# A change to a kernel

A Trainium2 kernel in raw Bass. Each change is traced through the code before it is run; then its result is given, and at the end why.

## The inputs

From the reference program:

~~~python
kernel_name = 'mk_gnn_resnorm_d4_gnn_r32_2a4489'
~~~

The reference program's inputs, by name, type and shape:

~~~text
x: float32 [3125, 64]
src: int32 [103125]
dst: int32 [103125]
edge_attr_64: float32 [103125, 64]
edge_type_8: int32 [103125]
edge_weight1: float32 [103125, 1]
L0_gnn_weight: float32 [8, 64, 64]
L0_gnn_h_bias: float32 [64]
L0_gnn_loop_weight: float32 [64, 64]
L1_gnn_W: float32 [64, 64]
L1_gnn_b: float32 [64]
L1_gnn_gamma: float32 [64]
L1_gnn_beta: float32 [64]
L3_gnn_W1: float32 [64, 64]
L3_gnn_b1: float32 [64]
L3_gnn_W2: float32 [64, 64]
L3_gnn_b2: float32 [64]
L3_gnn_linear_coef: float32 [64, 1]
~~~

## The kernel

This version passes the check below. Parts that the changes do not touch are left out, as marked.

~~~python
import concourse.bass as bass
from concourse import mybir
N = 3125
F = 64
E = 103125
R = 8
P = 128
NT = -(-N // P)
TAIL = N - (NT - 1) * P
J = 15
BE = P * J
NB = -(-E // BE)
assert NB % 2 == 0
LAST = E - BE
REPEATED = ((NB - 1) * BE - LAST) // J
assert REPEATED * J == (NB - 1) * BE - LAST
LOOKED_UP = [0, 1, 2]
WINDOW = 128
W1 = F + 1
BANK_TILES = [(0, 7), (7, 14), (14, 21), (21, NT)]
PAIRS = [(0, 1, 2), (3, 4, 5), (6, 7)]
TRIO = 3
TRIOS = J // TRIO
assert TRIOS % 2 == 1
SLOT_ROWS = NT + 1
EPS = 1e-5
STAGE_TILES = 3
STAGES = -(-NT // STAGE_TILES)
F32 = mybir.dt.float32
BF16 = mybir.dt.bfloat16
I32 = mybir.dt.int32
ALU = mybir.AluOpType
ACT = mybir.ActivationFunctionType
AX = mybir.AxisListType.X
GNN0, GNN1, GNN2, GNN3 = range(4)
def build(nc, A, out):
    def sb(name, shape, dt=F32):
        return nc.alloc_sbuf_tensor(name, list(shape), dt)
    def sem(name):
        return nc.alloc_semaphore(name)
    table = [nc.dram_tensor("table_typed", (N * R, F), F32, kind="Internal").ap(),
             nc.dram_tensor("table_gcn", (N, F), F32, kind="Internal").ap(),
             nc.dram_tensor("table_sym", (N, F), F32, kind="Internal").ap(),
             nc.dram_tensor("table_attn", (N, F), F32, kind="Internal").ap()]
    table_parts = nc.dram_tensor("table_parts", ((NT + 1) * P, 3 * F), BF16,
                                 kind="Internal").ap()
    scattered = [[nc.dram_tensor(f"scattered{g}_{k}", (P * SLOT_ROWS, W1), F32, kind="Internal").ap()
                  for k in range(TRIO)] for g in range(2)]
    ends = nc.dram_tensor("ends", (4, NB, BE), BF16, kind="Internal").ap()
    iota_row = sb("iota_row", [P, P])
    iota_tile = sb("iota_tile", [P, NT])
    node_no = sb("node_no", [P, NT])
    row_no = sb("row_no", [P, 1])
    ident = sb("ident", [P, P])
    ones = sb("ones", [P, P])
# ... lines 56 to 85 left out
    tmp = sb("tmp", [P, NT, F])
    agg = scratch[:, NT * F:].rearrange("p (t f) -> p t f", f=W1)
    x_parts = scratch[:, 0:NT * 3 * F // 2].bitcast(BF16).rearrange("p (t k f) -> p t k f", k=3, f=F)
# ... lines 89 to 106 left out
    rows = [sb(f"rows{s}", [P, J, W1]) for s in range(2)]
# ... lines 108 to 113 left out
    take_src = sb("take_src", [4, P], BF16)
    take_dst = sb("take_dst", [4, P], BF16)
    before = sb("before", [P, P])
# ... lines 117 to 132 left out
    xT = shared[0:F + 1, 0:NT * P]
    stage = [a[:, :, :].rearrange("p t f -> p (t f)")[:, 0:STAGE_TILES * R * F] for a in (tmp, agg, seed, xc, spread[1])]
    dst_hot = [halves[0][:, s * J * P // 2:(s + 1) * J * P // 2].bitcast(BF16).rearrange("p (j e) -> p j e", e=P)
               for s in range(2)]
    far_x = [halves[0][:, s * J * F:(s + 1) * J * F].rearrange("p (j f) -> p j f", f=F) for s in range(2)]
    parts = [a[:, 0:3 * J * W1 // 2 + 1].bitcast(BF16)[:, 0:3 * J * W1].rearrange("p (k j f) -> p k j f", k=3, f=W1)
             for a in (halves[1], seed[:, :, :].rearrange("p t f -> p (t f)"))]
    src_same = [h[:, 0:J * P // 2].bitcast(BF16).rearrange("p (j e) -> p j e", e=P) for h in whole]
    same = [h.rearrange("p (j e) -> p j e", e=P) for h in halves]
    src_hot = [shared[:, s * J * P // 2:(s + 1) * J * P // 2].bitcast(BF16).rearrange("p (j e) -> p j e", e=P)
               for s in range(2)]
    lookup = [halves[1 - c][:, 0:NT * P // 2].bitcast(BF16).rearrange("p (t e) -> p t e", e=P) for c in range(2)]
    src_tile = [sb(f"src_tile{s}", [P, J, NT], BF16) for s in range(2)]
    sums = [nc.alloc_psum_tensor(f"sums{g}", [P, 512], F32) for g in range(4)]
    bank_t = nc.alloc_psum_tensor("bank_t", [P, 512], F32)
    bank_h = nc.alloc_psum_tensor("bank_h", [P, 512], F32)
    wide = [nc.alloc_psum_tensor(f"wide{g}", [P, 512], F32) for g in range(2)]
    part = [bank_t[:, 384:384 + W1], bank_h[:, 384:384 + W1]]
    chunk_src = [wide[1 - c][:, 0:P] for c in range(2)]
    found = [wide[1 - c][:, 256:256 + 3 * F] for c in range(2)]
    degs = wide[0][:, 0:NT]
    src_in, dst_in, x_in, wts_in, w_in = sem("src_in"), sem("dst_in"), sem("x_in"), sem("wts_in"), sem("w_in")
    consts = sem("consts")
    zeroed = sem("zeroed")
    dve_step = sem("dve_step")
    first_cast = sem("first_cast")
    first_bc = sem("first_bc")
    any_sum = sem("any_sum")
    any_col_ready = sem("any_col_ready")
    flag_ready = sem("flag_ready")
    idx0_ready = sem("idx0_ready")
    x_ready = sem("x_ready")
    tr_done = sem("tr_done")
    tr_copied = sem("tr_copied")
    prod_done = sem("prod_done")
    prod_used = sem("prod_used")
    stage_out = [sem(f"stage_out{g}") for g in range(len(stage))]
    types_in = sem("types_in")
    bias_ready = sem("bias_ready")
    seed_ready = sem("seed_ready")
    table_ready = sem("table_ready")
    table_out = sem("table_out")
    out_done = sem("out_done")
    src_hot_ready = sem("src_hot_ready")
    src_hot_used = sem("src_hot_used")
    src_cast = sem("src_cast")
    lookup_ready = sem("lookup_ready")
    rows_found = sem("rows_found")
    rows_put = sem("rows_put")
    root_in, root_done = sem("root_in"), sem("root_done")
    gelu_in, gelu_done = sem("gelu_in"), sem("gelu_done")
    ends_loaded = sem("ends_loaded")
    ends_cast = sem("ends_cast")
    ends_out = sem("ends_out")
    cleared = sem("cleared")
    landed = [sem("landed0"), sem("landed1")]
    scatter_ready = sem("scatter_ready")
    pool_seen = sem("pool_seen")
    hi_ready, mid_ready = sem("hi_ready"), sem("mid_ready")
    rest_ready = sem("rest_ready")
    parts_ready = sem("parts_ready")
    parts_out = sem("parts_out")
    final_in = [sem(f"final_in{k}") for k in range(TRIO)]
    class Sems:
        def __init__(self, way):
            self.rows_in = [sem(f"{way}_rows_in{s}") for s in range(2)]
            self.idx_staged = sem(f"{way}_idx_staged")
            self.ends_in = [sem(f"{way}_ends_in{s}") for s in range(2)]
            self.broadcast = sem(f"{way}_broadcast")
            self.compared = sem(f"{way}_compared")
    class SumSems(Sems):
        def __init__(self, way):
            super().__init__(way)
            self.main_done = sem(f"{way}_main_done")
            self.hot_ready = sem(f"{way}_hot_ready")
            self.spread_ready = sem(f"{way}_spread_ready")
            self.merged = sem(f"{way}_merged")
            self.mask_done = sem(f"{way}_mask_done")
# ... lines 211 to 234 left out
    SLOTS = 2
    FAR_SLOTS = 2 * J
    def bank_of(banks, s, n, S):
        return banks[(s * casts_of(S) + n) % 2]
    def casts_of(S):
        return TRIOS if S is near or not S.windowed else 2 * TRIOS
# ... lines 241 to 243 left out
    def edges(a):
        return a[0:(NB - 1) * BE].rearrange("(b p j) -> p b j", p=P, j=J)
    def gathered(layer):
        return J - LOOKED_UP[layer]
    def index_of(layer):
        return typed_i if layer == GNN0 else src_i
    def blocks(eng, body, peel):
        if peel:
            with eng.Fori(0, NB // 2 - 1) as i:
                body(i, False)
            body(NB // 2 - 1, True)
        else:
            with eng.Fori(0, NB // 2) as i:
                body(i, False)
    def attend_way(eng, run):
        count = eng.value_load(any_i[0:1, 0:1], min_val=0, max_val=NB * BE)
        with eng.If(count > 0):
            attend.windowed = False
            run(attend)
        with eng.Else():
            attend.windowed = True
            run(attend)
    def far_way(eng, run):
        count = eng.value_load(any_i[0:1, 0:1], min_val=0, max_val=NB * BE)
        with eng.If(count > 0):
            run()
    with nc.Block() as block:
        @block.sync
        def _(sp):
# ... lines 273 to 293 left out
            def ends_load(i, last):
                for s in range(2):
                    sp.wait_ge(near.broadcast, TRIOS * (2 * i + s) + TRIOS)
                    sp.dma_start(ends_row[s][:, :], ends[:, bass.ds(2 * i + s, 1), :].rearrange("r b e -> r (b e)"))\
                      .then_inc(near.ends_in[s], 16)
            blocks(sp, ends_load, False)
            def attributes(v, s, start):
                sp.dma_start(ea[s][:, :], A["edge_attr_64"][bass.ds(start, BE), :]
                             .rearrange("(p j) f -> p (j f)", j=J)).then_inc(attend.ea_in[s], 16)
            def block_ends(v, s):
                sp.dma_start(ends_row[s][:, :], ends[:, bass.ds(v, 1), :].rearrange("r b e -> r (b e)"))\
                  .then_inc(attend.ends_in[s], 16)
            def window(v, s):
                first_node = sp.value_load(win_i[0:1, bass.ds(v, 1)], min_val=0, max_val=N - 1)
                sp.dma_start(win_x[s][:, :], table_parts[bass.ds(first_node, P), :]).then_inc(attend.win_in[s], 16)
            def store_table(layer, source):
                sp.dma_start(table[layer][0:(NT - 1) * P, :].rearrange("(t p) f -> p t f", p=P),
                             source[:, 0:NT - 1, 0:F]).then_inc(table_out, 16)
                sp.dma_start(table[layer][(NT - 1) * P:N, :], source[0:TAIL, NT - 1, 0:F]).then_inc(table_out, 16)
            for s in range(2):
                attributes(s, s, s * BE)
            sp.wait_ge(near.broadcast, TRIOS * (NB + SLOTS))
            for layer in (GNN1, GNN2):
                sp.wait_ge(table_ready, layer)
                store_table(layer, seed)
                def lookup_ends(i, last):
                    for s in range(2):
                        v = 2 * i + s
                        sp.wait_ge(src_cast, (layer - 1) * NB + v + 1)
                        sp.dma_start(ends_row[s][:, :], ends[:, bass.ds(v, 1), :].rearrange("r b e -> r (b e)"))\
                          .then_inc(near.ends_in[s], 16)
                blocks(sp, lookup_ends, False)
            sp.wait_ge(src_cast, 2 * NB + SLOTS)
            for s in range(2):
                block_ends(s, s)
            sp.wait_ge(parts_ready, 1)
            sp.dma_start(table_parts[0:(NT - 1) * P, :].rearrange("(t p) f -> p t f", p=P),
                         x_parts[:, 0:NT - 1, :, :].rearrange("p t k f -> p t (k f)")).then_inc(parts_out, 16)
            for t in (NT - 1, NT):
                sp.dma_start(table_parts[t * P:(t + 1) * P, :],
                             x_parts[:, NT - 1, :, :].rearrange("p k f -> p (k f)")).then_inc(parts_out, 16)
            def block_loads(S):
                def load(v, s, start):
                    sp.wait_ge(S.unit_done, 3 * v + 3)
                    attributes(v, s, start)
                    sp.wait_ge(S.broadcast, casts_of(S) * v + casts_of(S))
                    block_ends(v, s)
                    if S.windowed:
                        window(v, s)
# ... lines 343 to 366 left out
        def _(pool):
            pool.iota(iota_row[:, :], pattern=[[1, P]], base=0, channel_multiplier=0,
                      allow_small_or_imprecise_dtypes=True).then_inc(consts, 1)
            pool.iota(iota_tile[:, :], pattern=[[1, NT]], base=0, channel_multiplier=0,
                      allow_small_or_imprecise_dtypes=True).then_inc(consts, 1)
            pool.iota(row_no[:, :], pattern=[[0, 1]], base=0, channel_multiplier=1,
                      allow_small_or_imprecise_dtypes=True).then_inc(consts, 1)
            def gathers(layer, S, v0):
                def body(i, last):
                    for s in range(2):
                        v = 2 * i + s
                        if S is near:
                            pool.wait_ge(S.idx_staged, v0 + v + 1)
                            pool.sem_inc(pool_seen, 1)
                        else:
                            pool.wait_ge(S.merged, (v0 + v) * J + J)
                            pool.tensor_copy(idx[:, s, :], index_of(layer)[:, bass.ds(v * J, J)]).then_inc(S.idx_staged, 1)
                            pool.wait_ge(S.idx_staged, 1)
                            pool.sem_clear(S.idx_staged)
                        for j in range(gathered(layer) if S is near else J):
                            pool.indirect_dma_start(
                                out=rows[s][:, j, 0:F], out_offset=None, in_=table[layer][:, :],
                                in_offset=bass.IndirectOffsetOnAxis(ap=idx[:, s, j:j + 1], axis=0),
                            ).then_inc(S.rows_in[s], 16)
# ... lines 391 to 409 left out
            for layer in range(3):
# ... lines 411 to 416 left out
                if layer == GNN0:
                    pool.wait_ge(flag_ready, 1)
                pool.wait_ge(near.main_done, SLOTS + (layer + 1) * NB)
                far_way(pool, lambda: gathers(layer, far, layer * NB))
            def scatters(S):
                def fetch(s, v):
                    if S.windowed:
                        return
                    pool.tensor_copy(far_idx[:, s, :], dst_i[:, bass.ds(v * J, J)]).then_inc(S.idx_staged, 1)
                    pool.wait_ge(S.idx_staged, 1)
                    pool.sem_clear(S.idx_staged)
                    for j in range(J):
                        pool.indirect_dma_start(
                            out=far_x[s][:, j, :], out_offset=None, in_=table[GNN3][:, :],
                            in_offset=bass.IndirectOffsetOnAxis(ap=far_idx[:, s, j:j + 1], axis=0)).then_inc(S.rows_in[s], 16)
                def body(i, last):
                    for s in range(2):
                        v = 2 * i + s
                        for q in range(TRIOS):
                            n = s * TRIOS + q
                            pool.wait_ge(S.seen_copied, v * TRIOS + q + 1 + SLOTS)
                            pool.sem_inc(pool_seen, 1)
                            if q == 0 and not last:
                                fetch(s, v + 2)
                            pool.wait_ge(landed[n % 2], i * (16 * TRIO * TRIOS) + 16 * TRIO * (n // 2 + 1))
                            pool.sem_inc(pool_seen, 1)
                            if q == 1:
                                pool.sem_inc(S.blocks_in, 1)
                            for k in range(TRIO):
                                j = q * TRIO + k
                                pool.indirect_dma_start(
                                    out=scattered[n % 2][k][:, :],
                                    out_offset=bass.IndirectOffsetOnAxis(ap=idx[:, s, j:j + 1], axis=0),
                                    in_=rows[s][:, j, :], in_offset=None, compute_op=ALU.add).then_inc(landed[n % 2], 16)
                pool.sem_inc(S.blocks_in, 1)
                if not S.windowed:
# ... lines 453 to 459 left out
        def _(act):
# ... lines 461 to 467 left out
            act.dma_start(coef[:, :], A["L3_gnn_linear_coef"].rearrange("f o -> (f o)").partition_broadcast(P))\
               .then_inc(wts_in, 16)
            for h in range(2):
                q = slice(h * F, (h + 1) * F)
                act.dma_start(mlp1[q, q], A["L3_gnn_W1"]).then_inc(wts_in, 16)
                act.dma_start(mlp2[q, q], A["L3_gnn_W2"]).then_inc(wts_in, 16)
                act.dma_start(mlp_b1[q, :], A["L3_gnn_b1"].rearrange("(f o) -> f o", o=1)).then_inc(wts_in, 16)
            def copy_transposed(base):
                for g in range(-(-NT // 4)):
                    n = min(4, NT - 4 * g) * P
                    act.wait_ge(tr_done, base + g + 1)
                    act.activation(xT[0:F, 4 * g * P:4 * g * P + n], (bank_t, bank_h)[g % 2][0:F, 0:n], ACT.Copy)\
                       .then_inc(tr_copied, 1)
            roots = [0]
            def root(a):
                roots[0] += 1
                act.wait_ge(root_in, roots[0])
                act.activation(a[:, :], a[:, :], ACT.Sqrt).then_inc(root_done, 1)
            def stage_idx(layer):
                def body(i, last):
                    for s in range(2):
                        v = 2 * i + s
                        act.wait_ge(near.main_done, layer * NB + v + 1)
                        act.activation(idx[:, s, :], index_of(layer)[:, bass.ds(v * J, J)], ACT.Copy).then_inc(near.idx_staged, 1)
                blocks(act, body, False)
            def transposed(v, u):
                n = len(PAIRS[u]) * P
                act.wait_ge(attend.t_ready, 3 * v + u + 1)
                act.activation(eaT[u][:, 0:n], bank_t[:, 0:n], ACT.Copy).then_inc(attend.t_copied, 1)
            def hidden(v, u):
                n = len(PAIRS[u]) * P
                act.wait_ge(attend.h_ready, 3 * v + u + 1)
                act.wait_ge(attend.unit_done, 3 * v + u + 4)
                act.activation(hidT[u][:, 0:n], bank_h[:, 0:n], ACT.Tanh, bias=mlp_b1[:, 0:1])\
                   .then_inc(attend.hid_ready, 1)
            copy_transposed(0)
            for t in range(NT):
                g = t // STAGE_TILES
                act.wait_ge(prod_done, t + 1)
                if t % STAGE_TILES == 0 and g >= len(stage):
                    act.wait_ge(stage_out[g % len(stage)], 16 * (g // len(stage)))
                act.activation(stage[g % len(stage)][:, t % STAGE_TILES * R * F:(t % STAGE_TILES + 1) * R * F],
                               wide[t % 2][:, :], ACT.Copy).then_inc(prod_used, 1)
# ... lines 511 to 517 left out
            act.wait_ge(gelu_in, 1)
            act.activation(xc[:, :, :], tmp[:, :, :], ACT.Gelu).then_inc(gelu_done, 1)
            root(stat2)
            root(stat)
# ... lines 522 to 531 left out
                def weighted_part(v, s, k):
                    act.wait_ge(S.part_ready, 2 * v + k + 1)
                    act.activation(parts[s][:, k, :, :], weighted[:, :, :], ACT.Copy).then_inc(S.part_cast, 1)
                def body(i, last):
                    for s in range(2):
                        v = 2 * i + s
                        ahead = not (last and s == 1)
                        act.wait_ge(S.logit_ready, v + 1)
                        act.activation(attn[:, s, :], logit[:, s, :], ACT.Exp).then_inc(S.attn_ready, 1)
                        if ahead:
                            transposed(v + 1, 1)
                        weighted_part(v, s, 0)
                        if ahead:
                            hidden(v + 1, 1)
                            transposed(v + 1, 2)
                        weighted_part(v, s, 1)
                        if ahead:
                            hidden(v + 1, 2)
                        if not last:
                            transposed(v + 2, 0)
                        act.wait_ge(S.blocks_in, v + 1)
                        act.activation(idx[:, s, :], scat_i[:, bass.ds(v * J, J)], ACT.Copy)
                        for q in range(TRIOS):
                            act.wait_ge(S.seen, v * TRIOS + q + 1)
                            act.activation(rows[s][:, q * TRIO:(q + 1) * TRIO, :],
                                           sums[2 + (s + q) % 2][:, 0:TRIO * W1].rearrange("p (j f) -> p j f", f=W1),
                                           ACT.Copy).then_inc(S.seen_copied, 1)
                        if not last:
                            hidden(v + 2, 0)
                blocks(act, body, True)
            act.wait_ge(table_ready, GNN3)
            act.activation(x_parts[:, :, 0, :], x[:, :, :], ACT.Copy).then_inc(hi_ready, 1)
            act.wait_ge(rest_ready, 1)
            act.activation(x_parts[:, :, 1, :], tmp[:, :, :], ACT.Copy).then_inc(mid_ready, 1)
            act.wait_ge(flag_ready, 1)
            attend_way(act, mlp)
            root(stat2)
        @block.tensor
        def _(pe):
# ... lines 571 to 577 left out
            def transpose_nodes(base):
                for g in range(-(-NT // 4)):
                    if g >= 2:
                        pe.wait_ge(tr_copied, base + g - 1)
                    for k in range(min(4, NT - 4 * g)):
                        last = pe.transpose((bank_t, bank_h)[g % 2][0:F, k * P:(k + 1) * P], x[:, 4 * g + k, :], ident[:, :])
                    last.then_inc(tr_done, 1)
            def start_sums(lhsT):
                for g, (t0, t1) in enumerate(BANK_TILES):
                    for t in range(t0, t1):
                        lhs, rhs = lhsT(t)
                        pe.matmul(sums[g][:, (t - t0) * W1:(t - t0 + 1) * W1], lhs, rhs,
                                  start=(t == t0), stop=True, skip_group_check=True)
            def merge(slot, done):
                for g, (t0, t1) in enumerate(BANK_TILES):
                    last = pe.matmul(sums[g][:, 0:(t1 - t0) * W1], spread_hot[:, slot, :],
                                     spread[slot][:, t0:t1, :].rearrange("p t f -> p (t f)"),
                                     start=False, stop=True, skip_group_check=True)
                last.then_inc(done, 1)
            def unit_transpose(S, v, k, s, u):
                if u == 0:
                    pe.wait_ge(S.ea_in[s], 16 * (k + 1))
                pe.wait_ge(S.t_copied, 3 * v + u + 1)
                for c, q in enumerate(PAIRS[u]):
                    at = min(2 * q, J - 2) * F
                    last = pe.transpose(bank_t[:, c * P:(c + 1) * P], ea[s][:, at:at + P], ident[:, :])
                last.then_inc(S.t_ready, 1)
            def unit_hidden(S, v, u, first=False):
                n = len(PAIRS[u]) * P
                pe.wait_ge(S.t_copied, 3 * v + u + 2)
                if not first:
                    pe.wait_ge(S.hid_ready, 3 * v + u)
                pe.matmul(bank_h[:, 0:n], mlp1[:, :], eaT[u][:, 0:n], start=True, stop=True)\
                  .then_inc(S.h_ready, 1)
            def unit_out(S, v, u):
                pe.wait_ge(S.hid_ready, 3 * v + u + 1)
                if u == 0:
                    pe.wait_ge(S.mlp_copied, v + 1)
                for c, q in enumerate(PAIRS[u]):
                    at = min(2 * q, J - 2) * F
                    last = pe.matmul(wide[at // 512][:, at % 512:at % 512 + P], hidT[u][:, c * P:(c + 1) * P],
                                     mlp2[:, :], start=True, stop=True)
                last.then_inc(S.unit_done, 1)
            def broadcast(S, v, k, s, n, take, banks):
                if n == 0:
                    pe.wait_ge(S.ends_in[s], 16 * (k + 1))
                pe.wait_ge(S.compared, casts_of(S) * v + n + 1)
                q = n % TRIOS
                chunks = ends_row[s][:, :].rearrange("r (p j) -> r j p", j=J)[:, q * TRIO:(q + 1) * TRIO, :]
                pe.matmul(bank_of(banks, s, n, S)[:, 0:TRIO * P], take[:, :], chunks, start=True, stop=True)\
                  .then_inc(S.broadcast, 1)
            def near_blocks(layer, v0):
                S = near
                looks_up = LOOKED_UP[layer]
                n0 = v0 - NB
                c0 = sum(LOOKED_UP[:layer]) * NB
                def cast_src(v, k, s):
                    pe.wait_ge(S.ends_in[s], (k + v0 // 2) * 16 + 16)
                    chunks = ends_row[s][:, :].rearrange("r (p j) -> r j p", j=J)
                    for c in range(looks_up):
                        mm = pe.matmul(chunk_src[c], take_src[:, :], chunks[:, J - 1 - c, :], start=True, stop=True)
                    mm.then_inc(src_cast, 1)
                def find_rows(v):
                    for c in range(looks_up):
                        pe.wait_ge(lookup_ready, v * looks_up + c0 + c + 1)
                        for t in range(NT):
                            mm = pe.matmul(found[c], lookup[c][:, t, :], x_parts[:, t, :, :].rearrange("p k f -> p (k f)"),
                                           start=(t == 0), stop=(t == NT - 1))
                        mm.then_inc(rows_found, 1)
                if looks_up:
                    cast_src(0, 0, 0)
                    find_rows(0)
                    pe.wait_ge(rows_put, n0 + 1)
                    cast_src(1, 0, 1)
                def body(i, last):
                    for s in range(2):
                        v = 2 * i + s
                        if layer == GNN1:
                            pe.wait_ge(src_hot_ready, v + 1)
                            for j in range(J):
                                mm = pe.matmul(degs, src_hot[s][:, j, :], src_tile[s][:, j, :],
                                               start=False, stop=True, skip_group_check=True)
                            mm.then_inc(src_hot_used, 1)
                        pe.wait_ge(S.hot_ready, v0 + v + 1)
                        before_it = sum(NB // 2 * 16 * gathered(k) for k in range(layer))
                        pe.wait_ge(S.rows_in[s], i * (16 * gathered(layer)) + before_it + 16 * gathered(layer))
                        if looks_up:
                            pe.wait_ge(rows_put, n0 + v + 1)
                        for j in range(J):
                            mm = pe.matmul(part[s], hot[s][:, j, :], rows[s][:, j, :], start=(j == 0), stop=(j == J - 1))
                        mm.then_inc(S.main_done, 1)
                        if looks_up and not (last and s == 1):
                            find_rows(v + 1)
                        if layer == GNN0:
                            for n in (0, 1):
                                broadcast(S, v, i, s, n, take_src, wide)
                        pe.wait_ge(S.spread_ready, v0 + v + 1)
                        merge(s, S.merged)
                        if layer == GNN0:
                            for n in range(2, TRIOS):
                                broadcast(S, v, i, s, n, take_src, wide)
                        if looks_up and not last:
                            pe.wait_ge(rows_put, n0 + v + 2)
                            cast_src(v + 2, i + 1, s)
                blocks(pe, body, looks_up)
            def far_blocks(v0):
                def body(i, last):
                    for s in range(2):
                        for j in range(J):
                            pe.wait_ge(far.spread_ready, (v0 + 2 * i + s) * J + j + 1)
                            merge((s + j) % 2, far.merged)
                blocks(pe, body, False)
            def attend_blocks(S):
                of_dst = casts_of(S) - TRIOS
                def cast(v, k, s, n):
                    if n == of_dst:
                        pe.wait_ge(S.seen_copied, v * TRIOS + SLOTS)
                    broadcast(S, v, k, s, n, take_dst if n < of_dst else take_src, sums[2:4])
                def take(v, k, s, q):
                    if not S.windowed:
                        return
                    if q == 0:
                        pe.wait_ge(S.win_in[s], 16 * (k + 1))
                        pe.wait_ge(S.msg_done, v + 1)
                    pe.wait_ge(S.compared, casts_of(S) * v + q + 1 + SLOTS)
                    for j in range(q * TRIO, (q + 1) * TRIO):
                        for p in range(3):
                            mm = pe.matmul(sums[j // 8][:, j % 8 * F:j % 8 * F + F], dst_hot[s][:, j, :],
                                           win_x[s][:, p * F:(p + 1) * F], start=(p == 0), stop=(p == 2))
                    if q == TRIOS - 1:
                        mm.then_inc(S.taken, 1)
                def sum_same(v, s, after):
                    pe.wait_ge(S.weighted, v + 1)
                    pe.wait_ge(S.compared, after + SLOTS)
                    for q in range(TRIOS):
                        pe.wait_ge(S.seen_copied, v * TRIOS + q + 1)
                        for k in range(TRIO):
                            j = q * TRIO + k
                            for p in range(3):
                                mm = pe.matmul(sums[2 + (s + q) % 2][:, k * W1:(k + 1) * W1], src_same[s][:, j, :],
                                               parts[s][:, p, j, :], start=(p == 0), stop=(p == 2))
                        mm.then_inc(S.seen, 1)
                def body(i, last):
                    for s in range(2):
                        v = 2 * i + s
                        if last and s == 1:
                            for q in range(TRIOS):
                                cast(v, i, s, of_dst + q)
                            sum_same(v, s, casts_of(S) * NB)
                            continue
                        w, k, t = v + 1, i + s, 1 - s
                        def src(*trios):
                            for q in trios:
                                cast(v, i, s, of_dst + q)
                        def dst(*trios):
                            for q in trios:
                                if q < of_dst:
                                    cast(w, k, t, q)
                        src(0, 1)
                        unit_transpose(S, w, k, t, 1)
                        src(2)
                        unit_out(S, w, 0)
                        src(3)
                        unit_hidden(S, w, 1)
                        src(4)
                        unit_transpose(S, w, k, t, 2)
                        dst(0)
                        unit_out(S, w, 1)
                        dst(1)
                        take(w, k, t, 0)
                        unit_hidden(S, w, 2)
                        dst(2)
                        take(w, k, t, 1)
                        dst(3)
                        take(w, k, t, 2)
                        unit_out(S, w, 2)
                        dst(4)
                        take(w, k, t, 3)
                        take(w, k, t, 4)
                        if not last:
                            unit_transpose(S, v + 2, i + 1, s, 0)
                        sum_same(v, s, casts_of(S) * w + of_dst)
                        if not last:
                            unit_hidden(S, v + 2, 0)
# ... lines 762 to 770 left out
            pe.wait_ge(first_cast, 1)
            pe.matmul(sums[0][:, 0:NB], ones[0:1, :], first_f[0:1, :], start=True, stop=True).then_inc(first_bc, 1)
            pe.wait_ge(types_in, 48)
            pe.wait_ge(bias_ready, 1)
            pe.wait_ge(tr_copied, -(-NT // 4))
            for t in range(NT):
                pe.wait_ge(prod_used, t + 1)
                pe.matmul(wide[t % 2][:, :], xT[:, t * P:(t + 1) * P], w_types[:, :, :].rearrange("i r o -> i (r o)"),
                          start=True, stop=True).then_inc(prod_done, 1)
            pe.wait_ge(any_col_ready, 1)
            pe.matmul(sums[1][0:1, 0:1], any_col[:, 0:1], ones[:, 0:1], start=True, stop=True).then_inc(any_sum, 1)
            pe.wait_ge(flag_ready, 1)
            start_sums(lambda t: (xT[0:F, t * P:(t + 1) * P], w_loop[:, :]))
# ... lines 784 to 790 left out
            for g in range(-(-NT // 4)):
                pe.wait_ge(prod_used, NT + g + 1)
                for k in range(min(4, NT - 4 * g)):
                    t = 4 * g + k
                    mm = pe.matmul(wide[g % 2][:, k * F:(k + 1) * F], xT[0:F, t * P:(t + 1) * P], w_gcn[:, :],
                                   start=True, stop=True)
                mm.then_inc(prod_done, 1)
            pe.wait_ge(seed_ready, 1)
            pe.matmul(degs, zero_mat[:, :], iota_tile[:, :], start=True, stop=True, skip_group_check=True)
# ... lines 800 to 815 left out
        def _(dve):
            steps = [0]
            def step(ins):
                steps[0] += 1
                ins.then_inc(dve_step, 1)
                dve.wait_ge(dve_step, steps[0])
            def rowwise(a):
                return a.unsqueeze(2).to_broadcast([P, NT, F])
            def featurewise(a):
                return a.unsqueeze(1).to_broadcast([P, NT, F])
            roots = [0]
            def inverse_root(a):
                roots[0] += 1
                step(dve.reciprocal(a[:, :], a[:, :]))
                dve.sem_inc(root_in, 1)
                dve.wait_ge(root_done, roots[0])
            def layer_norm(src, dst, mean=stat, var=stat2):
                step(dve.tensor_reduce(mean[:, :], src, axis=AX, op=ALU.add))
                step(dve.tensor_scalar(mean[:, :], mean[:, :], 1.0 / F, None, ALU.mult))
                step(dve.tensor_tensor(xc[:, :, :], src, rowwise(mean[:, :]), ALU.subtract))
                step(dve.tensor_tensor(dst, xc[:, :, :], xc[:, :, :], ALU.mult))
                step(dve.tensor_reduce(var[:, :], dst, axis=AX, op=ALU.add))
                step(dve.tensor_scalar(var[:, :], var[:, :], 1.0 / F, EPS, ALU.mult, ALU.add))
                inverse_root(var)
                step(dve.tensor_tensor(dst, xc[:, :, :], rowwise(var[:, :]), ALU.mult))
            def read_sums(layer, all_near):
                dve.wait_ge(near.merged, SLOTS + all_near)
                far_way(dve, lambda: far_blocks(layer, layer * NB))
                for g, (t0, t1) in enumerate(BANK_TILES):
                    last = dve.tensor_copy(agg[:, t0:t1, :], sums[g][:, 0:(t1 - t0) * W1].rearrange("p (t f) -> p t f", f=W1))
                step(last)
            def edge_scale(layer, s, j, c):
                return weight[:, bass.ds(c, 1)] if layer in (GNN0, GNN1) else None
            def one_hot(out_, numbers, value, scale):
                if scale is None:
                    return dve.tensor_scalar(out_, numbers, value, None, ALU.is_equal)
                return dve.tensor_scalar(out_, numbers, value, scale, ALU.is_equal, ALU.mult)
            def compare_src(S, v, s, n, banks):
                q = n % TRIOS
                dve.wait_ge(S.broadcast, casts_of(S) * (v + SLOTS) + n + 1)
                dve.tensor_tensor(src_same[s][:, q * TRIO:(q + 1) * TRIO, :],
                                  bank_of(banks, s, n, S)[:, 0:TRIO * P].rearrange("p (j e) -> p j e", e=P),
                                  src_f[:, bass.ds(v * J + q * TRIO, TRIO)].unsqueeze(2).to_broadcast([P, TRIO, P]),
                                  ALU.is_equal).then_inc(S.compared, 1)
            def compare_dst(S, v, s, n, banks):
                dve.wait_ge(S.broadcast, casts_of(S) * (v + SLOTS) + n + 1)
                dve.tensor_scalar(dst_hot[s][:, n * TRIO:(n + 1) * TRIO, :].rearrange("p j e -> p (j e)"),
                                  bank_of(banks, s, n, S)[:, 0:TRIO * P], win_f[:, bass.ds(v, 1)], None,
                                  ALU.is_equal).then_inc(S.compared, 1)
            def attend_blocks(S):
                of_dst = casts_of(S) - TRIOS
                def embeddings(v, s):
                    dve.wait_ge(S.unit_done, 3 * v + 9)
                    for g in range(2):
                        n = 8 if g == 0 else J - 8
                        mm = dve.tensor_tensor(mlp_out[s][:, 8 * g:8 * g + n, :],
                                               wide[g][:, 0:n * F].rearrange("p (j f) -> p j f", f=F),
                                               mlp_b2[:, :].unsqueeze(1).to_broadcast([P, n, F]), ALU.add)
                    mm.then_inc(S.mlp_copied, 1)
                def compare(v, s, n):
                    (compare_dst if n < of_dst else compare_src)(S, v, s, n, sums[2:4])
                def body(i, last):
                    for s in range(2):
                        v = 2 * i + s
                        w, t = v + 1, 1 - s
                        dsts = [] if last and s == 1 else list(range(of_dst))
                        dve.wait_ge(S.mlp_copied, v + 2)
                        if S.windowed:
                            dve.wait_ge(S.taken, v + 1)
                            for g in range(2):
                                n = 8 if g == 0 else J - 8
                                mm = dve.tensor_tensor(msg[s][:, 8 * g:8 * g + n, 0:F], mlp_out[s][:, 8 * g:8 * g + n, :],
                                                       sums[g][:, 0:n * F].rearrange("p (j f) -> p j f", f=F), ALU.mult)
                        else:
                            dve.wait_ge(S.rows_in[s], (i + 1) * (16 * J))
                            mm = dve.tensor_tensor(msg[s][:, :, 0:F], mlp_out[s][:, :, :], far_x[s], ALU.mult)
                        mm.then_inc(S.msg_done, 1)
                        dve.wait_ge(S.msg_done, v + 2)
                        dve.tensor_tensor(prod[:, :, :], msg[s][:, :, 0:F],
                                          coef[:, :].unsqueeze(1).to_broadcast([P, J, F]), ALU.mult).then_inc(S.prod_ready, 1)
                        dve.wait_ge(S.prod_ready, v + 1)
                        dve.tensor_reduce(logit[:, s, :], prod[:, :, :], axis=AX, op=ALU.add).then_inc(S.logit_ready, 1)
                        for q in (0, 1):
                            compare(v, s, of_dst + q)
                        dve.wait_ge(S.attn_ready, v + 1)
                        dve.tensor_tensor(weighted[:, :, :], msg[s][:, :, :],
                                          attn[:, s, :].unsqueeze(2).to_broadcast([P, J, W1]), ALU.mult).then_inc(S.part_ready, 1)
                        for q in (2, 3, 4):
                            compare(v, s, of_dst + q)
                        dve.wait_ge(S.part_ready, 2 * v + 1)
                        dve.wait_ge(S.part_cast, 2 * v + 1)
                        dve.tensor_tensor(weighted[:, :, :], weighted[:, :, :], parts[s][:, 0, :, :], ALU.subtract)\
                           .then_inc(S.part_ready, 1)
                        for n in dsts[0:2]:
                            compare(w, t, n)
                        dve.wait_ge(S.part_ready, 2 * v + 2)
                        dve.wait_ge(S.part_cast, 2 * v + 2)
                        dve.tensor_tensor(parts[s][:, 2, :, :], weighted[:, :, :], parts[s][:, 1, :, :], ALU.subtract)\
                           .then_inc(S.weighted, 1)
                        for n in dsts[2:]:
                            compare(w, t, n)
                        if not (last and s == 1):
                            embeddings(w, t)
                for n in range(of_dst):
                    compare(0, 0, n)
                embeddings(0, 0)
                blocks(dve, body, True)
            def table_parts_in_sbuf():
                step(dve.tensor_copy(x_parts[:, :, 0, :], seed[:, :, 0:F]))
                step(dve.tensor_tensor(tmp[:, :, :], seed[:, :, 0:F], x_parts[:, :, 0, :], ALU.subtract))
                step(dve.tensor_copy(x_parts[:, :, 1, :], tmp[:, :, :]))
                step(dve.tensor_tensor(x_parts[:, :, 2, :], tmp[:, :, :], x_parts[:, :, 1, :], ALU.subtract))
            def near_blocks(layer, v0):
                S = near
                looks_up = LOOKED_UP[layer]
                n0 = v0 - NB
                c0 = sum(LOOKED_UP[:layer]) * NB
                def look_up(v):
                    dve.wait_ge(src_cast, n0 + v + 1 + SLOTS)
                    for c in range(looks_up):
                        dve.tensor_tensor(lookup[c], chunk_src[c].unsqueeze(1).to_broadcast([P, NT, P]),
                                          node_no[:, :].unsqueeze(2).to_broadcast([P, NT, P]), ALU.is_equal)\
                           .then_inc(lookup_ready, 1)
                def put_rows(v, s):
                    for c in range(looks_up):
                        dve.wait_ge(rows_found, v * looks_up + c0 + c + 1)
                        mm = dve.tensor_reduce(rows[s][:, J - 1 - c, 0:F], found[c].rearrange("p (k f) -> p f k", k=3),
                                               axis=AX, op=ALU.add)
                    mm.then_inc(rows_put, 1)
                def one_hots(v, s):
                    dve.wait_ge(S.main_done, v0 + v + 1)
                    if layer == GNN2:
                        mm = dve.tensor_tensor(hot[s][:, :, :], iota_row[:, :].unsqueeze(1).to_broadcast([P, J, P]),
                                               rel[:, bass.ds(v * J, J)].unsqueeze(2).to_broadcast([P, J, P]), ALU.is_equal)
                    else:
                        for j in range(J):
                            mm = one_hot(hot[s][:, j, :], iota_row[:, :], rel[:, bass.ds(v * J + j, 1)],
                                         edge_scale(layer, s, j, v * J + j))
                    mm.then_inc(S.hot_ready, 1)
                def body(i, last):
                    for s in range(2):
                        v = 2 * i + s
                        if layer == GNN1:
                            dve.wait_ge(src_hot_used, v + 1)
                            dve.tensor_tensor(src_hot[s][:, :, :], iota_row[:, :].unsqueeze(1).to_broadcast([P, J, P]),
                                              src_lo[:, bass.ds(v * J, J)].unsqueeze(2).to_broadcast([P, J, P]), ALU.is_equal)
                            dve.tensor_tensor(src_tile[s][:, :, :], iota_tile[:, :].unsqueeze(1).to_broadcast([P, J, NT]),
                                              src_hi[:, bass.ds(v * J, J)].unsqueeze(2).to_broadcast([P, J, NT]), ALU.is_equal)\
                               .then_inc(src_hot_ready, 1)
                        if not (last and s == 1):
                            one_hots(v + 1, 1 - s)
                            if looks_up:
                                look_up(v + 1)
                        dve.wait_ge(S.merged, v0 + v + 1)
                        one_hot(spread_hot[:, s, :], iota_row[:, :], win_lo[:, bass.ds(v, 1)], None)
                        dve.wait_ge(S.main_done, v0 + v + SLOTS + 1)
                        dve.tensor_tensor(spread[s][:, 0:NT, :], part[s].unsqueeze(1).to_broadcast([P, NT, W1]),
                                          win_mask[:, bass.ds(v, 1), :].rearrange("p b t -> p (b t)").unsqueeze(2)
                                          .to_broadcast([P, NT, W1]), ALU.mult).then_inc(S.spread_ready, 1)
                        if looks_up and not (last and s == 1):
                            put_rows(v + 1, 1 - s)
                        if layer == GNN0:
                            for n in range(TRIOS):
                                dve.wait_ge(S.broadcast, TRIOS * (v + SLOTS) + n + 1)
                                for k in range(TRIO):
                                    c = v * J + n * TRIO + k
                                    mm = dve.scalar_tensor_tensor(
                                        same[s][:, n * TRIO + k, :], bank_of(wide, s, n, S)[:, k * P:(k + 1) * P], src_f[:, bass.ds(c, 1)],
                                        before[:, :], ALU.is_equal, ALU.mult, accum_out=earlier[:, bass.ds(c, 1)])
                                mm.then_inc(S.compared, 1)
                if looks_up:
                    table_parts_in_sbuf()
# ... lines 988 to 995 left out
            def far_blocks(layer, v0):
                S = far
                def body(i, last):
                    for s in range(2):
                        v = 2 * i + s
                        dve.wait_ge(S.rows_in[s], (i + v0 // 2) * (16 * J) + 16 * J)
                        for j in range(J):
                            q = (s + j) % 2
                            g = (v0 + v) * J + j
                            dve.wait_ge(S.merged, g + FAR_SLOTS - 1)
                            dve.tensor_scalar(far_mask[:, q, :], iota_tile[:, :], far_hi[:, bass.ds(v * J + j, 1)],
                                              None, ALU.is_equal).then_inc(S.mask_done, 1)
                            one_hot(spread_hot[:, q, :], iota_row[:, :], far_lo[:, bass.ds(v * J + j, 1)],
                                    edge_scale(layer, s, j, v * J + j))
                            dve.wait_ge(S.mask_done, g + 1)
                            dve.tensor_tensor(spread[q][:, 0:NT, :],
                                              rows[s][:, j, :].unsqueeze(1).to_broadcast([P, NT, W1]),
                                              far_mask[:, q, :].unsqueeze(2).to_broadcast([P, NT, W1]), ALU.mult)\
                               .then_inc(S.spread_ready, 1)
# ... lines 1015 to 1046 left out
            def cast_ends(n):
                dve.wait_ge(ends_loaded, 32 * (n + 1))
                if n:
                    dve.wait_ge(ends_out, 16 * 6 * n)
                step(dve.tensor_copy(ends_ab[0], ends_i))
                dve.tensor_tensor(ends_ab[1], ends_i, ends_ab[0], ALU.subtract).then_inc(ends_cast, 1)
# ... lines 1053 to 1184 left out
INPUTS = ["x", "src", "dst", "edge_attr_64", "edge_type_8", "edge_weight1", "L0_gnn_weight", "L0_gnn_h_bias",
          "L0_gnn_loop_weight", "L1_gnn_W", "L1_gnn_b", "L1_gnn_gamma", "L1_gnn_beta", "L3_gnn_W1", "L3_gnn_b1",
          "L3_gnn_W2", "L3_gnn_b2", "L3_gnn_linear_coef"]
def kernel(**inputs):
# ... lines 1189 to 1193 left out
    for name in INPUTS:
        a = np.ascontiguousarray(inputs[name])
        arrays["in_" + name] = a
        A[name] = nc.dram_tensor("in_" + name, a.shape, mybir.dt.from_np(a.dtype), kind="ExternalInput").ap()
    out = nc.dram_tensor("out_0", (N, F), F32, kind="ExternalOutput").ap()
# ... lines 1199 to 1202 left out
~~~

## The check

Each version is built for the chip and then run in the instruction-level simulator with its race detector on. The run must end, and the outputs must be finite and agree with the reference within bounds. A version can fail by a data race, a semaphore race, a deadlock, NaN or inf, wrong values, a read of memory that it has not written, or a refusal by the build. The simulator fills memory that was never written with NaN and refuses most reads of bytes that still belong to an earlier tile. The race detector takes semaphore waits and drains, with what follows from them, as order. Queue order serves between TensorE's matmuls and transposes, except in the row-tile case below; on another engine it does not order a compute instruction's write after an earlier compute instruction's read, whatever the distance. It also counts as data races, when nothing orders them, two engines on one PSUM bank and 32-partition quadrant, reads included; two matmuls from different row tiles of one tiling mode into one bank and quadrant; and two Pool instructions in which different Q7 cores both read or both write the same 16 partitions, the cores being counted from each operand's start partition. A wait on an engine's compute instruction covers its earlier compute instructions. Most reads of SBUF or PSUM bytes last written under another tensor's name are refused, padding included.

## Change 1, to the kernel above

~~~diff
--- before.py
+++ after.py
@@ -14,7 +14,7 @@
 LAST = E - BE
 REPEATED = ((NB - 1) * BE - LAST) // J
 assert REPEATED * J == (NB - 1) * BE - LAST
-LOOKED_UP = [0, 1, 2]
+LOOKED_UP = [0, 2, 3]
 WINDOW = 128
 W1 = F + 1
 BANK_TILES = [(0, 7), (7, 14), (14, 21), (21, NT)]
@@ -148,8 +148,12 @@
     bank_h = nc.alloc_psum_tensor("bank_h", [P, 512], F32)
     wide = [nc.alloc_psum_tensor(f"wide{g}", [P, 512], F32) for g in range(2)]
     part = [bank_t[:, 384:384 + W1], bank_h[:, 384:384 + W1]]
+    act_lookup = tmp[:, :, :].rearrange("p t f -> p (t f)")[:, 0:NT * P // 2].bitcast(BF16)\
+        .rearrange("p (t e) -> p t e", e=P)
     chunk_src = [wide[1 - c][:, 0:P] for c in range(2)]
     found = [wide[1 - c][:, 256:256 + 3 * F] for c in range(2)]
+    act_src = [b[:, 0:P] for b in (bank_t, bank_h)]
+    act_found = [b[:, P:P + 3 * F] for b in (bank_t, bank_h)]
     degs = wide[0][:, 0:NT]
     src_in, dst_in, x_in, wts_in, w_in = sem("src_in"), sem("dst_in"), sem("x_in"), sem("wts_in"), sem("w_in")
     consts = sem("consts")
@@ -177,6 +181,9 @@
     src_hot_used = sem("src_hot_used")
     src_cast = sem("src_cast")
     lookup_ready = sem("lookup_ready")
+    tmp_free = sem("tmp_free")
+    distances = sem("distances")
+    act_lookup_ready = sem("act_lookup_ready")
     rows_found = sem("rows_found")
     rows_put = sem("rows_put")
     root_in, root_done = sem("root_in"), sem("root_done")
@@ -483,12 +490,23 @@
                 roots[0] += 1
                 act.wait_ge(root_in, roots[0])
                 act.activation(a[:, :], a[:, :], ACT.Sqrt).then_inc(root_done, 1)
+            def look_up(n, s):
+                act.wait_ge(src_cast, n + 1 + SLOTS)
+                for t in range(NT):
+                    last = act.activation(act_lookup[:, t, :], act_src[s], ACT.Abs, bias=node_no[:, t:t + 1], scale=-1.0)
+                last.then_inc(distances, 1)
+                act.wait_ge(distances, n + 1)
+                act.activation(act_lookup, act_lookup, ACT.Relu, bias=ones[:, 0:1], scale=-1.0).then_inc(act_lookup_ready, 1)
             def stage_idx(layer):
                 def body(i, last):
                     for s in range(2):
                         v = 2 * i + s
                         act.wait_ge(near.main_done, layer * NB + v + 1)
                         act.activation(idx[:, s, :], index_of(layer)[:, bass.ds(v * J, J)], ACT.Copy).then_inc(near.idx_staged, 1)
+                        if LOOKED_UP[layer]:
+                            look_up((layer - 1) * NB + v, s)
+                if LOOKED_UP[layer]:
+                    act.wait_ge(tmp_free, layer)
                 blocks(act, body, False)
             def transposed(v, u):
                 n = len(PAIRS[u]) * P
@@ -635,18 +653,24 @@
                     pe.wait_ge(S.ends_in[s], (k + v0 // 2) * 16 + 16)
                     chunks = ends_row[s][:, :].rearrange("r (p j) -> r j p", j=J)
                     for c in range(looks_up):
-                        mm = pe.matmul(chunk_src[c], take_src[:, :], chunks[:, J - 1 - c, :], start=True, stop=True)
+                        mm = pe.matmul(chunk_src[c] if c < looks_up - 1 else act_src[s], take_src[:, :],
+                                       chunks[:, J - 1 - c, :], start=True, stop=True)
                     mm.then_inc(src_cast, 1)
-                def find_rows(v):
+                def find_rows(v, s):
                     for c in range(looks_up):
-                        pe.wait_ge(lookup_ready, v * looks_up + c0 + c + 1)
+                        by_act = c == looks_up - 1
+                        if by_act:
+                            pe.wait_ge(act_lookup_ready, n0 + v + 1)
+                        else:
+                            pe.wait_ge(lookup_ready, v * (looks_up - 1) + c0 - n0 + c + 1)
                         for t in range(NT):
-                            mm = pe.matmul(found[c], lookup[c][:, t, :], x_parts[:, t, :, :].rearrange("p k f -> p (k f)"),
+                            mm = pe.matmul(act_found[s] if by_act else found[c],
+                                           (act_lookup if by_act else lookup[c])[:, t, :], x_parts[:, t, :, :].rearrange("p k f -> p (k f)"),
                                            start=(t == 0), stop=(t == NT - 1))
                         mm.then_inc(rows_found, 1)
                 if looks_up:
                     cast_src(0, 0, 0)
-                    find_rows(0)
+                    find_rows(0, 0)
                     pe.wait_ge(rows_put, n0 + 1)
                     cast_src(1, 0, 1)
                 def body(i, last):
@@ -667,7 +691,7 @@
                             mm = pe.matmul(part[s], hot[s][:, j, :], rows[s][:, j, :], start=(j == 0), stop=(j == J - 1))
                         mm.then_inc(S.main_done, 1)
                         if looks_up and not (last and s == 1):
-                            find_rows(v + 1)
+                            find_rows(v + 1, 1 - s)
                         if layer == GNN0:
                             for n in (0, 1):
                                 broadcast(S, v, i, s, n, take_src, wide)
@@ -925,6 +949,7 @@
                 step(dve.tensor_tensor(tmp[:, :, :], seed[:, :, 0:F], x_parts[:, :, 0, :], ALU.subtract))
                 step(dve.tensor_copy(x_parts[:, :, 1, :], tmp[:, :, :]))
                 step(dve.tensor_tensor(x_parts[:, :, 2, :], tmp[:, :, :], x_parts[:, :, 1, :], ALU.subtract))
+                dve.sem_inc(tmp_free, 1)
             def near_blocks(layer, v0):
                 S = near
                 looks_up = LOOKED_UP[layer]
@@ -932,14 +957,15 @@
                 c0 = sum(LOOKED_UP[:layer]) * NB
                 def look_up(v):
                     dve.wait_ge(src_cast, n0 + v + 1 + SLOTS)
-                    for c in range(looks_up):
+                    for c in range(looks_up - 1):
                         dve.tensor_tensor(lookup[c], chunk_src[c].unsqueeze(1).to_broadcast([P, NT, P]),
                                           node_no[:, :].unsqueeze(2).to_broadcast([P, NT, P]), ALU.is_equal)\
                            .then_inc(lookup_ready, 1)
                 def put_rows(v, s):
                     for c in range(looks_up):
                         dve.wait_ge(rows_found, v * looks_up + c0 + c + 1)
-                        mm = dve.tensor_reduce(rows[s][:, J - 1 - c, 0:F], found[c].rearrange("p (k f) -> p f k", k=3),
+                        parts_of = found[c] if c < looks_up - 1 else act_found[s]
+                        mm = dve.tensor_reduce(rows[s][:, J - 1 - c, 0:F], parts_of.rearrange("p (k f) -> p f k", k=3),
                                                axis=AX, op=ALU.add)
                     mm.then_inc(rows_put, 1)
                 def one_hots(v, s):
~~~

### Trace

1. The diff, hunk by hunk.
- `LOOKED_UP` becomes [0, 2, 3]. It feeds `gathered` (15, 13, 12), `before_it`, `c0` and `looks_up`.
- New views: `act_lookup` over `tmp`, `act_src[s]` at columns 0:128 and `act_found[s]` at 128:320 of `bank_t`/`bank_h`.
- New semaphores: `tmp_free`, `distances`, `act_lookup_ready`.
- ACT gains `look_up` inside `stage_idx`, plus a wait on `tmp_free`.
- PE `cast_src` and `find_rows` send the last chunk through the ACT views; `find_rows` takes `s`.
- DVE adds `sem_inc(tmp_free)`, compares `looks_up - 1` chunks, and `put_rows` reads `act_found[s]` for the last one.

2. Shapes. NT = 25 and P = 128, so `act_lookup` takes 25*128/2 = 1600 fp32 words. `tmp` has 25*64 = 1600, an exact fit. `act_found` ends at column 320 and `part` occupies 384:449, so no columns of a bank overlap. Each matmul output stays inside one bank. No SBUF is added.

3. Counts, with NB = ceil(103125/1920) = 54.
- `lookup_ready`: GNN1 gives one per block, and PE waits for v*1 + 0 - 0 + 1. GNN2 gives two per block, and PE waits for 2v + 108 - 54 + c + 1 = 54 + 2v + c + 1. GNN1 left 54, so block 0 waits for 55 and 56. Correct.
- `rows_found`: GNN1 runs to 108. In GNN2, DVE waits for 3v + 108 + c + 1. Correct.
- `act_lookup_ready` and `distances`: n = (layer-1)*54 + v, and the waits use n + 1. In GNN2, `n0` = 54, so PE waits for 55 at v = 0. Correct; the last is 108.
- `rows_in`: before GNN1, 27*16*15 = 6480; before GNN2, 27*16*28 = 12096. Pool issues `gathered(layer)` DMAs of 16 per block. Equal.

4. Does `degs` survive in GNN1? It accumulates in `wide[0]` with `start=False`. With `looks_up` = 2, c = 0 uses `chunk_src[0]` and `found[0]` in `wide[1]`, and c = 1 goes to `bank_t`/`bank_h`. The Trainium skill's PSUM page confines a start flag's clearing to the output's own bank and quadrants. `wide[0]` is not touched in GNN1.

5. Are the values right? `act_src` holds the source number of edge e on every partition. Abs(-1*src + node_no[p, t]) is an integer distance below 4096. Rounding to bf16 keeps 0 as 0 and every other value at 1 or more. Relu(1 - d) is then 1 or 0, the same one-hot that `is_equal` made. Function, scale and a [P, 1] bias match what the ScalarE page says an ACTIVATE computes; ACT may read PSUM and write bf16 to SBUF.

6. ACT on itself. The 25 Abs instructions end with `then_inc(distances, 1)` on the last, then `act.wait_ge(distances, n + 1)`. That wait covers all 25 before Relu reads them. Relu has identical input and output patterns. The next block's Abs waits for `src_cast`, which PE reaches only after waiting for this block's `act_lookup_ready`.

7. ACT overwriting `tmp` against PE's reads. For v = 1, `cast_src(1, 0, 1)` follows `find_rows(0, 0)` on PE, and ACT waits for src_cast >= n + 3 with the initial SLOTS of 2. For a middle v = 20, `cast_src(20)` is issued in body 18 after `find_rows(19)`. For v = 53 it is issued in body 51 after `find_rows(52)`. The wait on the cast covers the earlier matmuls. The initial 2 is an unseen line, but DVE's own `src_cast` wait has the same offset.

8. First use of `tmp` in a layer. `table_parts_in_sbuf` writes and reads it in `step`s, each waited for, and only then issues `dve.sem_inc(tmp_free, 1)`. ACT waits for 1 in GNN1 and 2 in GNN2. The increment is a sequencer instruction, yet no DVE access of `tmp` is pending at that point. The same wait orders the earlier awaited DVE setup of `ones` and `node_no`; their writes are among the omitted lines. After the layer, DVE passes `near.merged`, which follows the last `find_rows` on PE, before using `tmp` again.

9. Bank conflicts, prologue. `cast_src(0)` writes `bank_t`. DVE's last `part[0]` read of the previous layer was closed by PE's `spread_ready` wait. ACT reads `act_src[0]`; PE next writes `found[0]` in `wide[1]`, and touches `bank_t` only after `act_lookup_ready`. DVE reads `act_found[0]`; PE waits for `rows_put` n0+1, then writes `bank_h` for block 1. Transpose copies before the layer are partly omitted; `xT` must be complete before the products, so those reads should be over.

10. Bank conflicts, body v = 0 (s = 0). `main` writes `bank_t` after rows_put n0+1, while ACT may be reading `act_src[1]` in `bank_h`. Different banks. DVE then reads `part[0]` in `bank_t` while `find_rows(1, 1)` writes `wide` and `bank_h`, the latter after `act_lookup_ready`. `cast_src(2, 1, 0)` writes `bank_t` after spread_ready (DVE's `part[0]` read finished) and after rows_put n0+2. ACT's read of block 0 ended long before.

11. Body v = 1 mirrors this: `main` writes `bank_h` after rows_put n0+2; ACT reads block 2 in `bank_t`; `find_rows(2, 0)` writes `bank_t` after ACT finishes, and DVE's `part[0]` read of block 0 was closed by spread_ready in body 0. At v = 53, neither `find_rows` nor a cast follows. ACT and DVE meet in one bank only if ACT reads `act_src[s]` while DVE reads bank s: `part[s]` of v-2 is closed before the cast, and `act_found[s]` of v comes after ACT.

12. Does a `start=True` destroy a live sum? `part[s]`'s group is finished when the next start in its bank is issued, and `act_found[s]` has been consumed before `main`. Nothing else accumulates in those banks during the layer.

13. Can ACT's added waits deadlock? At v = 0 ACT waits for `tmp_free`, which DVE gives at the start of its layer without needing a staged index. Then idx 0 is staged, and `src_cast` comes from PE's prologue, which needs only loaded ends. At v = 1 main_done must be layer*54 + 2, already met. idx 1 comes after look_up(0), and PE needs idx 1's rows only in body 1. At v = 2 ACT waits for main(0), then for cast(2), which PE issues after find_rows(1); that needs look_up(1), already done by ACT. No cycle.

14. Row columns. c = 2 writes `rows[s][:, 12, 0:F]`, and Pool gathers j = 0..11 in GNN2. PE consumed the old contents before `rows_found`, which DVE waits for. The `put_rows` calls before the body lie in omitted lines (near_blocks partly left out); its signature is unchanged, while both printed `find_rows` calls were updated.

15. Weighing. No count, bank, alias or value error was found. The riskiest new access is ACT's read of `act_src[s]` beside PE and DVE traffic in `bank_t`/`bank_h`. The alternation by `s` and `pe.wait_ge(act_lookup_ready, n0 + v + 1)` close it. The remainder of doubt is in the unseen aliases of `tmp` and the unseen prologue lines. The forecast is a pass.

Verdict before the run: it passes the check (chance of passing: 87 in 100).

### Result

The version passed the check.

## Why change 1 passed

A near version failed with a data race:

~~~text
RaceCondition: Single-core race (core 0)
WRITE(tmp) without proper synchronization with prior op READ(tmp) which is DVE instruction #1820, but this WRITE is only synchronized with DVE instructions through #1816.
Prior Instruction I-7355 : DVE TensorTensor wait:S[dve_step]>=65 out=[dt.bfloat16@scratch_set+128:[[6450, 128], [192, 25], [1, 64]]] in=[dt.float32@tmp_set:[[1600, 128], [1, 1600]], dt.bfloat16@scratch_set+64:[[6450, 128], [192, 25], [1, 64]]] op=AluOpType.subtract  update:S[dve_step]++1
[cut]
~~~

From that version to this one:

~~~diff
--- before.py
+++ after.py
@@ -182,4 +182,5 @@
     src_cast = sem("src_cast")
     lookup_ready = sem("lookup_ready")
+    tmp_free = sem("tmp_free")
     distances = sem("distances")
     act_lookup_ready = sem("act_lookup_ready")
@@ -505,4 +506,6 @@
                         if LOOKED_UP[layer]:
                             look_up((layer - 1) * NB + v, s)
+                if LOOKED_UP[layer]:
+                    act.wait_ge(tmp_free, layer)
                 blocks(act, body, False)
             def transposed(v, u):
@@ -947,4 +950,5 @@
                 step(dve.tensor_copy(x_parts[:, :, 1, :], tmp[:, :, :]))
                 step(dve.tensor_tensor(x_parts[:, :, 2, :], tmp[:, :, :], x_parts[:, :, 1, :], ALU.subtract))
+                dve.sem_inc(tmp_free, 1)
             def near_blocks(layer, v0):
                 S = near
~~~

The place that could most easily break is the first ACT write of each lookup layer into `tmp`. `act_lookup` is a view of all 1600 words of `tmp`, and `table_parts_in_sbuf` on DVE uses `tmp` as its scratch at the start of the same layer.

PE's prologue `cast_src(0, 0, 0)` waits for the loaded ends and not for that DVE work. ACT's `act.wait_ge(src_cast, n + 1 + SLOTS)` therefore does not show that DVE is done with `tmp`. Before the change only DVE's own compares followed, and they write `lookup[c]`, not `tmp`.

The near version lacks `dve.sem_inc(tmp_free, 1)` and `act.wait_ge(tmp_free, layer)`. Its message names the pair's DVE side: the subtract reading `tmp_set` and writing `scratch_set+128`, which is the `x_parts[:, :, 2, :]` step, DVE instruction #1820. The write was ordered only through #1816. The write is likely ACT's first Abs.

In the passing version each `step` waits for its own `dve_step` increment, so `tmp_free` rises only after that subtract has completed. ACT waits for 1 in GNN1 and 2 in GNN2. Later blocks are ordered by PE issuing each new `cast_src` after the preceding `find_rows`. The deciding rule is in the check's text: semaphore waits, with what follows from them, count as order.

The trace in hindsight. The forecast was right. Step 8 decided it: it found the DVE use of `tmp` and closed it with `tmp_free`, the very lines the near version lacks. Step 7 closed reuse between blocks, and steps 9 to 11 the banks.

Recounted: 1600 words, `rows_in` bases 6480 and 12096, `lookup_ready` base 54 in GNN2, `rows_found` base 108, and 108 as the last `act_lookup_ready`. All agree. 

Steps 7, 9 and 14 leaned on omitted lines: the initial `src_cast` credit, the transpose reads before the layer, and the `put_rows` calls before the body. The pass settles those for the simulator only. No run on the chip is shown.

To carry over. When another engine gets a scratch buffer as its new output, check that its first write in each layer waits for the old owner's last read. A wait on the input's producer need not cover that read: here `src_cast` does not, since PE's prologue cast does not wait for it.
